# A change to a kernel

A Trainium2 kernel in raw Bass. Each change is traced through the code before it is run; then its result is given, and at the end why.

## The inputs

From the reference program:

~~~python
kernel_name = 'mk_adaln_d1_jaxref_r8_531f03'
~~~

The reference program's inputs, by name, type and shape:

~~~text
L0_attn_x: float32 [8, 512, 128]
L0_attn_ln1_g: float32 [128]
L0_attn_ln1_b: float32 [128]
L0_attn_ln2_g: float32 [128]
L0_attn_ln2_b: float32 [128]
L0_attn_att_time_mix: float32 [1, 1, 128]
L0_attn_att_combined_mix: float32 [1, 1, 128]
L0_attn_time_decay: float32 [128]
L0_attn_time_first: float32 [128]
L0_attn_Wk: float32 [128, 128]
L0_attn_Wv: float32 [128, 128]
L0_attn_Wr: float32 [128, 128]
L0_attn_Wo: float32 [128, 128]
L0_attn_ffn_time_mix: float32 [1, 1, 128]
L0_attn_ffn_combined_mix: float32 [1, 1, 128]
L0_attn_Fk: float32 [512, 128]
L0_attn_Fv: float32 [128, 512]
L0_attn_Fr: float32 [128, 128]
L0_ffn_w_router: float32 [16, 128]
L0_ffn_gate_up_proj: float32 [16, 128, 512]
L0_ffn_down_proj: float32 [16, 256, 128]
L0_ffn_w_gate: float32 [256, 128]
L0_ffn_w_up: float32 [256, 128]
L0_ffn_w_down: float32 [128, 256]
L0_c: float32 [8, 128]
L0_wmod: float32 [128, 768]
~~~

## The kernel

This version passes the check below. Parts that the changes do not touch are left out, as marked.

~~~python
import numpy as np
def program(nc, ins, out_t):
    import contextlib
    import concourse.bass as bass
    from concourse import mybir
    F32, I32, BF16 = mybir.dt.float32, mybir.dt.int32, mybir.dt.bfloat16
    ALU, ACT, AX = mybir.AluOpType, mybir.ActivationFunctionType, mybir.AxisListType
    NB, T, C = ins["x"].shape
    P = 128
    NT = T // P
    NTT = NB * NT
    H = ins["FkT"].shape[1]
    HC = H // P
    CHUNKS = (0, 2, 1, 3)
    E = ins["routerT"].shape[1]
    F = ins["gateT"].shape[1]
    FC = F // P
    NBLK = NTT + E - 1
    ROW = 2 * C + 4
    NUM = 2 * C
    ROOM = NB * T + P
    PADS = E * ROOM
    SPARE = NBLK - NTT
    LAG = 3
    DEPTH = 6
    EPS, KMAX = 1e-5, 60.0
    HALF = C // 2
    ctx = contextlib.ExitStack()
    with ctx:
        def sb(name, shape, dt=F32):
            return ctx.enter_context(nc.sbuf_tensor(name, shape, dt))
        ident = sb("ident", [P, P])
        ones_bf = sb("ones_bf", [P, P], BF16)
        before_bf = sb("before_bf", [P, P], BF16)
        vecs = sb("vecs", [P, 10])
        derived = sb("derived", [P, 12])
        modc = sb("modc", [P, 6, NB])
# ... lines 38 to 45 left out
        Wr = sb("Wr", [P, C])
        Wo = sb("Wo", [P, C])
        Fk = sb("Fk", [P, H])
        Fv = sb("Fv", [P, HC, C])
        Fr = sb("Fr", [P, C])
        Wg = sb("Wg", [P, F])
        Wu = sb("Wu", [P, F])
        Wd = sb("Wd", [P, FC, C])
        router = sb("router", [P, E])
        h2_all = sb("h2_all", [P, NB * T])
        x3_rows = sb("x3_rows", [P, NB, T])
        gb_rows = sb("gb_rows", [P, NB, C])
        Wd_gb = sb("Wd_gb", [P, 2, FC, C])
        rows = sb("rows", [P, NTT, ROW])
        top = sb("top", [P, NTT])
        slot_i = sb("slot_i", [P, NTT], I32)
        hot = sb("hot", [P, 2, NT * E], BF16)
        seen = sb("seen", [P, 2, E], BF16)
        room_bf = sb("room_bf", [P, E], BF16)
        cand = sb("cand", [P, NT * E])
        best = sb("best", [P, NT])
        slot_f = sb("slot_f", [P, NT])
        hotsum = sb("hotsum", [P, E])
        iota_e = sb("iota_e", [P, NT * E])
        room = sb("room", [P, E])
# ... lines 71 to 79 left out
        table = sb("table", [P, 2], I32)
        up_experts = sb("up_experts", [P, E, 2 * F])
        down_experts = sb("down_experts", [P, FC, E, C])
        WORK = 27 * (T + 8)
        work = sb("work", [P, WORK])
        at = [0]
        def carve(n):
            a = at[0]
            at[0] += n
            assert at[0] <= WORK, (at[0], WORK)
            return work[:, a:a + n]
        def flat(t):
            return t.rearrange("p j c -> p (j c)")
        def tiles(ap):
            return ap.rearrange("p (j c) -> p j c", c=C)
        xtok, ht = tiles(carve(T)), tiles(carve(T))
# ... lines 96 to 99 left out
        n3t, n4t = carve(T), carve(T)
        relus = [carve(T) for _ in range(HC)]
        h2w, x3w = carve(T), carve(T)
        stat = [carve(3 * NT).rearrange("p (j s) -> p j s", s=3) for _ in range(4)]
        rstd = [carve(NT) for _ in range(4)]
        shift = [carve(NT) for _ in range(4)]
        eexp = carve(NT)
        neghalf = sb("neghalf", [P, NT])
        one = sb("one", [P, 1])
        at[0] = 0
        sg = [[carve(T) for _ in range(FC)] for _ in range(2)]
        xb = [carve(ROW) for _ in range(DEPTH)]
        xbT = [carve(P) for _ in range(2)]
        sge = [carve(F) for _ in range(2)]
        acte = [carve(F) for _ in range(2)]
        aT = [carve(F) for _ in range(2)]
        yb = [carve(C) for _ in range(DEPTH)]
        number = [carve(1).bitcast(I32) for _ in range(DEPTH)]
        pad_row = sb("pad_row", [P, NUM])
        pad_id = sb("pad_id", [P, SPARE + E, ROW - NUM])
        bank = [ctx.enter_context(nc.psum_tensor(f"bank{n}", [P, 512], F32)) for n in range(8)]
        bR, bK, bV, bT2, bX2, bT3, bFK, bFK2 = range(8)
        bFV, bLG, bT1, bFR, bT4, bRT = bR, bK, bV, bT2, bX2, bT3
        shared_banks = ((bT1, bFR, bFK, bFK2), (bR, bK, bX2, bT3))
        def tok(n):
            return bank[n][:].rearrange("p (j c) -> p j c", c=C)
        sorted_rows = nc.dram_tensor("sorted_rows", [PADS + (SPARE + E) * P, ROW], F32, kind="Internal").ap()
        class Signal:
            def __init__(self, name, per, unit=1):
                self.sem = ctx.enter_context(nc.semaphore(name))
                self.per, self.unit = per, unit
            def after(self, i, part=None):
                return (i * self.per + (self.per if part is None else part)) * self.unit
        L_small = Signal("L_small", 2, 16)
        L_wmod = Signal("L_wmod", 1, 16)
        L_att = Signal("L_att", 5, 16)
        L_ffn = Signal("L_ffn", 3, 16)
        L_shared = Signal("L_shared", 4, 16)
        L_experts = Signal("L_experts", 3, 16)
        L_pads = Signal("L_pads", 2 + E, 16)
        K_pool = Signal("K_pool", 16)
        K_dve = Signal("K_dve", 32)
        K_act = Signal("K_act", 5)
        K_pe = Signal("K_pe", 1 + NB // 2)
        K_rows = Signal("K_rows", NB)
        K_gbm = Signal("K_gbm", 2)
        K_gb = Signal("K_gb", 2)
        L_gb = Signal("L_gb", NT, 16)
        A_x = Signal("A_x", 1, 16)
        A_xT = Signal("A_xT", 1, 16)
        A_st = [Signal(f"A_st{n}", NT // 2) for n in range(4)]
        A_rs = [Signal(f"A_rs{n}", 4) for n in range(4)]
# ... lines 152 to 187 left out
        B_hot = Signal("B_hot", 4)
        B_seen = Signal("B_seen", 2)
        B_rank = Signal("B_rank", 1)
        B_slot = Signal("B_slot", 3)
        B_table = Signal("B_table", 13)
        B_out = Signal("B_out", NT, 16)
        C_gu = Signal("C_gu", 2 * FC)
        C_sg = Signal("C_sg", FC)
        C_act = Signal("C_act", FC)
        C_dn = Signal("C_dn", 1)
        C_scale = Signal("C_scale", 1)
        C_base = Signal("C_base", 1)
        C_out = Signal("C_out", 1, 16)
        D_x = [Signal(f"D_x{q}", 1, 16) for q in range(DEPTH)]
        D_t = Signal("D_t", 1)
        D_xT = Signal("D_xT", 1)
        D_gu = Signal("D_gu", 1)
        D_sg = Signal("D_sg", 1)
        D_act = Signal("D_act", 1)
        D_at = Signal("D_at", 1)
        D_aT = Signal("D_aT", 1)
        D_dn = Signal("D_dn", 1)
        D_y = Signal("D_y", 2)
        D_out = [Signal(f"D_out{q}", 1, 16) for q in range(DEPTH)]
        g1, b1, g2, b2, tm1, cm1, tdec, tfirst, tm2, cm2 = (vecs[:, n:n + 1] for n in range(10))
        tg1, tb1, tg2, tb2, mA1, mA2, ed, eu, e_td, om1, om2, _ = (derived[:, n:n + 1] for n in range(12))
        SA, CA, GA, SB_, CB, GB = range(6)
        wmod = up_experts[:, 0:2, :].rearrange("p a b -> p (a b)")[:, 0:6 * C]
        scb = h2_all[:].rearrange("p (b c) -> p b c", c=T)[:, :, 0:P]
        def batch(n):
            return 0 <= n < NB
        def block_no(n):
            return 0 <= n < NBLK
        def span(b, n):
            return slice(b * n, (b + 1) * n)
        block = ctx.enter_context(nc.Block())
        @block.sync
        def _(sp):
            def tokens(t, b):
                return t[b].rearrange("(j p) c -> p j c", p=P)
            def load_x(b):
                if b:
                    sp.wait_ge(A_n1.sem, A_n1.after(b - 1))
                sp.dma_start(xtok, tokens(ins["x"], b)).then_inc(A_x.sem, 16)
            def load_xT(b):
                if b:
                    sp.wait_ge(A_x3.sem, A_x3.after(b - 1))
                sp.dma_start(xT, ins["xT"][:, span(b, T)]).then_inc(A_xT.sem, 16)
            def base_out(b):
                sp.wait_ge(C_base.sem, C_base.after(b))
                sp.dma_start(tokens(out_t[0:NB * T].rearrange("(b t) c -> b t c", b=NB), b), tiles(x3_rows[:, b])).then_inc(C_out.sem, 16)
            sp.dma_start(cT[:], ins["cT"]).then_inc(L_small.sem, 16)
            sp.dma_start(vecs[:], ins["vecs"]).then_inc(L_small.sem, 16)
            sp.dma_start(wmod, ins["wmod"]).then_inc(L_wmod.sem, 16)
            load_x(0)
            sp.dma_start(Wk[:], ins["WkT"]).then_inc(L_att.sem, 16)
            sp.dma_start(Wv[:], ins["WvT"]).then_inc(L_att.sem, 16)
            sp.dma_start(Wr[:], ins["WrT"]).then_inc(L_att.sem, 16)
            sp.dma_start(Wo[:], ins["WoT"]).then_inc(L_att.sem, 16)
            sp.dma_start(router[:], ins["routerT"]).then_inc(L_att.sem, 16)
            sp.dma_start(Fk[:], ins["FkT"]).then_inc(L_ffn.sem, 16)
            sp.dma_start(Fv[:], ins["FvT"].rearrange("(k p) c -> p k c", p=P)).then_inc(L_ffn.sem, 16)
            sp.dma_start(Fr[:], ins["FrT"]).then_inc(L_ffn.sem, 16)
            load_xT(0)
            load_x(1)
            sp.dma_start(Wg[:], ins["gateT"]).then_inc(L_shared.sem, 16)
            sp.dma_start(Wu[:], ins["upT"]).then_inc(L_shared.sem, 16)
            sp.dma_start(Wd[:], ins["downT"].rearrange("(k p) c -> p k c", p=P)).then_inc(L_shared.sem, 16)
            sp.dma_start(down_experts[:, 0], ins["down"][:, 0:P, :].rearrange("e p c -> p e c")).then_inc(L_shared.sem, 16)
            sp.dma_start(down_experts[:, 1], ins["down"][:, P:2 * P, :].rearrange("e p c -> p e c")).then_inc(L_experts.sem, 16)
            load_x(2)
            sp.wait_ge(K_rows.sem, K_rows.after(0))
            sp.dma_start(up_experts[:, 0:E // 2, :], ins["gate_up"][0:E // 2].rearrange("e p f -> p e f")).then_inc(L_experts.sem, 16)
            sp.dma_start(up_experts[:, E // 2:, :], ins["gate_up"][E // 2:].rearrange("e p f -> p e f")).then_inc(L_experts.sem, 16)
            sp.wait_ge(K_gb.sem, K_gb.after(0))
            for j in range(NT):
                sp.dma_start(rows[:].rearrange("p (b j) r -> p b j r", j=NT)[:, :, j, C:2 * C], gb_rows[:]).then_inc(L_gb.sem, 16)
            for s in range(LAG, NB):
                load_x(s)
                load_xT(s - LAG + 1)
            sp.wait_ge(K_pool.sem, K_pool.after(0))
            pads = sorted_rows[PADS:, :].rearrange("(k p) r -> p k r", p=P)
            sp.dma_start(pads[:, :, 0:NUM], pad_row[:].rearrange("p (o r) -> p o r", o=1).broadcast_to([P, SPARE + E, NUM])).then_inc(L_pads.sem, 16)
            sp.dma_start(pads[:, :, NUM:], pad_id[:]).then_inc(L_pads.sem, 16)
            for b in range(NB - LAG + 1, NB):
                load_xT(b)
            for b in range(NB // 2):
                base_out(b)
            sp.wait_ge(L_pads.sem, L_pads.after(0, 2))
            sp.wait_ge(B_table.sem, B_table.after(0, 1))
            for e in range(E):
                at_row = nc.s_assert_within(sp.value_load(pad_at[0:1, e:e + 1]), e * ROOM, (e + 1) * ROOM - P,
                                            skip_runtime_bounds_check_because="a count is at most NB * T")
                sp.dma_start(sorted_rows[bass.ds(at_row, P), :], sorted_rows[PADS + (SPARE + e) * P:PADS + (SPARE + e + 1) * P, :]).then_inc(L_pads.sem, 16)
            for b in range(NB // 2, NB):
                base_out(b)
            sp.wait_ge(B_table.sem, B_table.after(0))
            sp.wait_ge(L_pads.sem, L_pads.after(0))
            sp.wait_ge(B_out.sem, B_out.after(NB - 1))
            for j in range(NBLK):
                q, i = j % DEPTH, j // DEPTH
                at_row = nc.s_assert_within(sp.value_load(table[j:j + 1, 1:2]), 0, PADS + (SPARE - 1) * P,
                                            skip_runtime_bounds_check_because="the table makes it as min(row, last)")
                if i:
                    sp.wait_ge(D_y.sem, D_y.after(j - DEPTH))
                sp.dma_start(xb[q], sorted_rows[bass.ds(at_row, P), :]).then_inc(D_x[q].sem, 16)
            for q in range(DEPTH):
                sp.wait_ge(D_out[q].sem, D_out[q].after((NBLK - 1 - q) // DEPTH))
        @block.gpsimd
        def _(pool):
            K = K_pool.sem
            pool.memset(one[:], 1.0).then_inc(K, 1)
            pool.memset(ident[:], 0.0).then_inc(K, 1)
            pool.memset(neghalf[:], -0.5).then_inc(K, 1)
            pool.wait_ge(K, 3)
            pool.affine_select(out=ident[:], in_=ident[:], compare_op=ALU.not_equal, fill=1.0, base=0,
                               pattern=[[-1, P]], channel_multiplier=1).then_inc(K, 1)
            pool.memset(ones_bf[:], 1.0).then_inc(K, 1)
            pool.wait_ge(K, 5)
            pool.affine_select(out=before_bf[:], in_=ones_bf[:], compare_op=ALU.is_gt, fill=0.0, base=0,
                               pattern=[[1, P]], channel_multiplier=-1).then_inc(K, 1)
            pool.memset(pad_row[:], 0.0).then_inc(K, 1)
            pool.iota(pad_id[:].bitcast(I32), pattern=[[P, SPARE + E], [0, ROW - NUM]], base=NB * T, channel_multiplier=1).then_inc(K, 1)
            pool.iota(rows[:, :, NUM:NUM + 1].bitcast(I32), pattern=[[P, NTT], [1, 1]], base=0, channel_multiplier=1).then_inc(K, 1)
            pool.memset(rows[:, :, NUM + 1:ROW], 0.0).then_inc(K, 1)
# ... lines 313 to 317 left out
            S = B_const.sem
# ... lines 319 to 329 left out
            def rs(n, b):
                pool.wait_ge(A_st[n].sem, A_st[n].after(b))
                S = A_rs[n]
                pool.tensor_scalar(rstd[n], stat[n][:, :, 2], 1.0 / C, EPS, ALU.mult, ALU.add).then_inc(S.sem, 1)
                pool.wait_ge(S.sem, S.after(b, 1))
                pool.tensor_tensor(rstd[n], rstd[n], neghalf[:], ALU.pow).then_inc(S.sem, 1)
                pool.wait_ge(S.sem, S.after(b, 2))
                pool.tensor_scalar(shift[n], stat[n][:, :, 1], -1.0, None, ALU.mult).then_inc(S.sem, 1)
                pool.wait_ge(S.sem, S.after(b, 3))
                pool.tensor_tensor(shift[n], shift[n], rstd[n], ALU.mult).then_inc(S.sem, 1)
            def modulate(b):
                if b % 2 == 0:
                    pool.wait_ge(K_rows.sem, K_rows.after(0, None if b else 2))
                pool.wait_ge(A_n1.sem, A_n1.after(b))
                ca, sa = (t[:, b:b + 1, :].broadcast_to([P, NT, C]) for t in (ca_rows, sa_rows))
                pool.tensor_tensor(ht, ht, ca, ALU.mult).then_inc(A_mod.sem, 1)
                pool.wait_ge(A_mod.sem, A_mod.after(b, 1))
                pool.tensor_tensor(ht, ht, sa, ALU.add).then_inc(A_mod.sem, 1)
            def square(c, b):
                pool.wait_ge(A_relu.sem, A_relu.after(b, CHUNKS.index(c) + 1))
                pool.tensor_tensor(relus[c], relus[c], relus[c], ALU.mult).then_inc(A_sqp.sem, 1)
            def scatter(b):
                pool.wait_ge(A_rows.sem, A_rows.after(b))
                if b == 0:
                    pool.wait_ge(L_gb.sem, L_gb.after(0))
                pool.wait_ge(B_slot.sem, B_slot.after(b))
                for n in range(b * NT, (b + 1) * NT):
                    pool.indirect_dma_start(sorted_rows, bass.IndirectOffsetOnAxis(slot_i[:, n:n + 1], 0),
                                            rows[:, n, :], None).then_inc(B_out.sem, 16)
            for s in range(NB + LAG + 1):
                if batch(s - 1):
                    rs(1, s - 1)
                if batch(s - 3):
                    square(1, s - 3)
                    square(3, s - 3)
                if batch(s):
                    rs(0, s)
                if batch(s - 2):
                    rs(2, s - 2)
                if batch(s):
                    modulate(s)
                if batch(s - 3):
                    rs(3, s - 3)
                if batch(s - 4):
                    scatter(s - 4)
            for b in range(NB):
                if b >= 2:
                    pool.wait_ge(C_dn.sem, C_dn.after(b - 2))
                pool.tensor_tensor(Wd_gb[:, b % 2], Wd[:], gb_rows[:, b:b + 1, :].broadcast_to([P, FC, C]), ALU.mult).then_inc(C_scale.sem, 1)
            pool.wait_ge(C_out.sem, C_out.after(NB - 1))
            for j in range(NBLK):
                q = j % DEPTH
                pool.wait_ge(D_y.sem, D_y.after(j))
                pool.indirect_dma_start(out_t, bass.IndirectOffsetOnAxis(number[q], 0), yb[q], None,
                                        compute_op=ALU.add).then_inc(D_out[q].sem, 16)
        @block.vector
        def _(dve):
            def stats(n, b, src):
                S = A_st[n]
                for j in range(0, NT, 2):
                    dve.bn_stats(stat[n][:, j:j + 2].rearrange("p j s -> p (j s)"),
                                 src[:, j:j + 2].rearrange("p j c -> p c j")).then_inc(S.sem, 1)
            K = K_dve.sem
            dve.wait_ge(L_small.sem, L_small.after(0))
            dve.wait_ge(K_act.sem, 1)
            dve.tensor_scalar(sc[:], sc[:], 1.0, None, ALU.add).then_inc(K, 1)
            dve.wait_ge(K, 1)
            dve.reciprocal(sc[:], sc[:]).then_inc(K, 1)
            dve.wait_ge(K, 2)
            dve.tensor_tensor(sc[:], sc[:], cT[:], ALU.mult).then_inc(K, 1)
            dve.wait_ge(K, 3)
            dve.tensor_copy(scb, sc[:].rearrange("p (b o) -> p b o", o=1).broadcast_to([P, NB, P])).then_inc(K, 1)
            dve.wait_ge(K_act.sem, 4)
            dve.tensor_scalar(om1, tm1, -1.0, 1.0, ALU.mult, ALU.add).then_inc(K, 1)
# ... lines 404 to 416 left out
            dve.wait_ge(K, 15)
            dve.tensor_scalar(decay[:], decay[:], ed, None, ALU.mult).then_inc(K, 1)
            dve.wait_ge(A_x.sem, A_x.after(0))
            stats(0, 0, xtok)
# ... lines 421 to 423 left out
            for n in (CA, CB):
                dve.tensor_scalar(modc[:, n], modc[:, n], 1.0, None, ALU.add).then_inc(K, 1)
            k = 19
            for n, s in ((GA, small[:, 0:2 * NB]), (GB, small[:, 2 * NB:4 * NB])):
                sign, mag = s[:, 0:NB], s[:, NB:2 * NB]
                dve.tensor_scalar(sign, modc[:, n], 0.0, 2.0, ALU.is_ge, ALU.mult).then_inc(K, 1)
                dve.wait_ge(K, k + 1)
                dve.tensor_scalar(sign, sign, -1.0, None, ALU.add).then_inc(K, 1)
                dve.tensor_scalar(mag, modc[:, n], -1.0, None, ALU.mult).then_inc(K, 1)
                dve.wait_ge(K, k + 3)
                dve.tensor_tensor(mag, mag, modc[:, n], ALU.max).then_inc(K, 1)
                dve.wait_ge(K, k + 4)
                dve.tensor_scalar(mag, mag, 0.25, None, ALU.max).then_inc(K, 1)
                dve.wait_ge(K, k + 5)
                dve.tensor_tensor(modc[:, n], mag, sign, ALU.mult).then_inc(K, 1)
                k += 6
            dve.wait_ge(L_att.sem, L_att.after(0))
            dve.tensor_scalar(Wo[:], Wo[:], 0.5, None, ALU.mult).then_inc(K, 1)
            dve.wait_ge(K, K_dve.after(0))
            dve.wait_ge(K_pool.sem, K_pool.after(0))
            def norm1_stats(b):
                dve.wait_ge(A_x.sem, A_x.after(b))
                stats(0, b, xtok)
            def norm2_stats(b):
                dve.wait_ge(A_mod.sem, A_mod.after(b))
                stats(1, b, ht)
            def mix1(b):
                dve.wait_ge(A_x1.sem, A_x1.after(b))
                dve.scalar_tensor_tensor(xm, x1p[:, 0:T], mA1, xm, ALU.mult, ALU.add).then_inc(A_mix.sem, 1)
                dve.wait_ge(A_mix.sem, A_mix.after(b, 1))
                dve.scalar_tensor_tensor(xm[HALF:], x1p[HALF:, 2:T + 2], cm1[HALF:], xm[HALF:], ALU.mult, ALU.add).then_inc(A_mix.sem, 1)
            def mix2(b):
                dve.wait_ge(A_x2.sem, A_x2.after(b))
                dve.scalar_tensor_tensor(xm2, x2p[:, 0:T], mA2, xm2, ALU.mult, ALU.add).then_inc(A_mix2.sem, 1)
                dve.wait_ge(A_mix2.sem, A_mix2.after(b, 1))
                dve.scalar_tensor_tensor(xm2[HALF:], x2p[HALF:, 2:T + 2], cm2[HALF:], xm2[HALF:], ALU.mult, ALU.add).then_inc(A_mix2.sem, 1)
            def clamp(b):
                dve.wait_ge(A_kv.sem, A_kv.after(b, 1))
                dve.tensor_scalar(ek, bank[bK][:], KMAX, None, ALU.min).then_inc(A_cl.sem, 1)
            def wkv(b):
                S = A_wkv
# ... lines 465 to 479 left out
            def norm3_stats(b):
                dve.wait_ge(A_wo.sem, A_wo.after(b))
                stats(2, b, tok(bX2))
            def residual(b):
                S = A_x3
                dve.wait_ge(A_th.sem, A_th.after(b))
                dve.wait_ge(A_fv.sem, A_fv.after(b))
                dve.wait_ge(A_xT.sem, A_xT.after(b))
                dve.scalar_tensor_tensor(er2, er2, 1.0, bank[bFV][:], ALU.add, ALU.mult).then_inc(S.sem, 1)
                dve.wait_ge(S.sem, S.after(b, 1))
                dve.scalar_tensor_tensor(er2, er2, 0.5, x2p[:, 1:T + 1], ALU.mult, ALU.add).then_inc(S.sem, 1)
                dve.wait_ge(S.sem, S.after(b, 2))
                dve.scalar_tensor_tensor(x3w, er2, modc[:, GA, b:b + 1], xT, ALU.mult, ALU.add).then_inc(S.sem, 1)
            def norm4_stats(b):
                dve.wait_ge(A_t3.sem, A_t3.after(b))
                stats(3, b, tok(bT3))
            def top_logit(b):
                dve.wait_ge(A_lg.sem, A_lg.after(b))
                lg = bank[bLG][:, 0:NT * E].rearrange("p (j e) -> p j e", e=E)
                dve.tensor_reduce(top[:, span(b, NT)], lg, AX.X, ALU.max).then_inc(A_top.sem, 1)
            def by_tile(t):
                return t.rearrange("p (j e) -> p j e", e=E)
            def over(t):
                return t.rearrange("p (j o) -> p j o", o=1).broadcast_to([P, NT, E])
            def chosen(b):
                S = B_hot
                dve.wait_ge(A_top.sem, A_top.after(b))
                dve.tensor_tensor(by_tile(cand[:]), by_tile(bank[bLG][:, 0:NT * E]), over(top[:, span(b, NT)]), ALU.is_equal).then_inc(S.sem, 1)
                dve.wait_ge(S.sem, S.after(b, 1))
                dve.tensor_tensor(cand[:], cand[:], iota_e[:], ALU.mult).then_inc(S.sem, 1)
                dve.wait_ge(S.sem, S.after(b, 2))
                dve.tensor_reduce(best[:], by_tile(cand[:]), AX.X, ALU.max).then_inc(S.sem, 1)
                dve.wait_ge(S.sem, S.after(b, 3))
                dve.tensor_tensor(by_tile(hot[:, b % 2]), by_tile(iota_e[:]), over(best[:]), ALU.is_equal).then_inc(S.sem, 1)
            def seen_so_far(b):
                S = B_seen
                dve.wait_ge(B_hot.sem, B_hot.after(b))
                dve.tensor_reduce(hotsum[:], by_tile(hot[:, b % 2]).rearrange("p j e -> p e j"), AX.X, ALU.add).then_inc(S.sem, 1)
                dve.wait_ge(S.sem, S.after(b, 1))
                dve.tensor_tensor(seen[:, (b + 1) % 2], seen[:, b % 2], hotsum[:], ALU.add).then_inc(S.sem, 1)
            def slots(b):
                S = B_slot
                dve.wait_ge(B_rank.sem, B_rank.after(b))
                dve.tensor_tensor(cand[:], bank[bRT][:, 0:NT * E], hot[:, b % 2], ALU.mult).then_inc(S.sem, 1)
                dve.wait_ge(S.sem, S.after(b, 1))
                dve.tensor_reduce(slot_f[:], by_tile(cand[:]), AX.X, ALU.add).then_inc(S.sem, 1)
                dve.wait_ge(S.sem, S.after(b, 2))
                dve.tensor_copy(slot_i[:, span(b, NT)], slot_f[:]).then_inc(S.sem, 1)
            def scored_rows(b):
                S = A_rows
                dve.wait_ge(A_es.sem, A_es.after(b))
                dve.tensor_scalar(eexp, eexp, 1.0, None, ALU.add).then_inc(S.sem, 1)
                dve.wait_ge(S.sem, S.after(b, 1))
                dve.reciprocal(eexp, eexp).then_inc(S.sem, 1)
                dve.wait_ge(S.sem, S.after(b, 2))
                dve.wait_ge(A_rt.sem, A_rt.after(b))
                dve.tensor_tensor(rows[:, span(b, NT), 0:C], tok(bRT),
                                  eexp.rearrange("p (j o) -> p j o", o=1).broadcast_to([P, NT, C]), ALU.mult).then_inc(S.sem, 1)
            dve.wait_ge(B_const.sem, B_const.after(0))
            for s in range(NB + LAG):
# ... lines 540 to 564 left out
            def shared_act(b):
                q = b % 2
                for c in range(FC):
                    dve.wait_ge(C_sg.sem, C_sg.after(b, c + 1))
                    dve.wait_ge(C_gu.sem, C_gu.after(b, FC + c + 1))
                    dve.tensor_tensor(sg[q][c], sg[q][c], bank[shared_banks[q][FC + c]][:], ALU.mult).then_inc(C_act.sem, 1)
            def shared_base(b):
                dve.wait_ge(C_dn.sem, C_dn.after(b))
                dve.tensor_tensor(x3_rows[:, b], bank[shared_banks[b % 2][0]][:], x3_rows[:, b], ALU.add).then_inc(C_base.sem, 1)
            shared_act(0)
            slots(NB - 1)
            S = B_table.sem
            counts = bank[bRT][:, NT * E:(NT + 1) * E]
            dve.tensor_tensor(pad_at[:], counts[0:1], room[0:1], ALU.add).then_inc(S, 1)
            dve.tensor_scalar(count_i[:], counts, float(P - 1), None, ALU.add).then_inc(S, 1)
            dve.wait_ge(S, 2)
            dve.tensor_scalar(count_i[:], count_i[:], P.bit_length() - 1, None, ALU.logical_shift_right).then_inc(S, 1)
            dve.wait_ge(S, 3)
            dve.tensor_copy(nblk[:], count_i[:]).then_inc(S, 1)
# ... lines 584 to 586 left out
            dve.wait_ge(S, 6)
            dve.tensor_scalar(past[:], bend[:], block_id[:], None, ALU.is_le).then_inc(S, 1)
            dve.wait_ge(S, 7)
            dve.tensor_tensor(skip[:], skip[:], past[:], ALU.mult).then_inc(S, 1)
            dve.tensor_reduce(passed[:, 0:1], past[:], AX.X, ALU.add).then_inc(S, 1)
            dve.wait_ge(S, 9)
            dve.tensor_reduce(passed[:, 1:2], skip[:], AX.X, ALU.add).then_inc(S, 1)
            dve.tensor_scalar(table[:, 0:1], passed[:, 0:1], float(E - 1), None, ALU.min).then_inc(S, 1)
            dve.wait_ge(S, 10)
            dve.scalar_tensor_tensor(passed[:, 1:2], block_id[:], float(P), passed[:, 1:2], ALU.mult, ALU.add).then_inc(S, 1)
            dve.wait_ge(S, 12)
            dve.tensor_scalar(table[:, 1:2], passed[:, 1:2], float(PADS + (SPARE - 1) * P), None, ALU.min).then_inc(S, 1)
            shared_base(0)
            shared_act(1)
            shared_base(1)
            for b in range(2, NB, 2):
                shared_act(b)
                shared_act(b + 1)
                shared_base(b)
                shared_base(b + 1)
            def expert_act(j):
                q = j % DEPTH
                dve.wait_ge(D_sg.sem, D_sg.after(j))
                dve.tensor_tensor(acte[j % 2], sge[j % 2], bank[2 + j % 2][:, F:2 * F], ALU.mult).then_inc(D_act.sem, 1)
            def expert_aT(j):
                dve.wait_ge(D_at.sem, D_at.after(j))
                dve.tensor_copy(aT[j % 2], bank[4 + j % 2][:, 0:F]).then_inc(D_aT.sem, 1)
            def expert_y(j):
                q = j % DEPTH
                if j >= DEPTH:
                    dve.wait_ge(D_out[q].sem, D_out[q].after(j // DEPTH - 1))
                dve.tensor_copy(number[q], xb[q][:, NUM:NUM + 1].bitcast(I32)).then_inc(D_y.sem, 1)
                dve.wait_ge(D_dn.sem, D_dn.after(j))
                dve.tensor_tensor(yb[q], bank[6 + j % 2][:, 0:C], xb[q][:, C:2 * C], ALU.mult).then_inc(D_y.sem, 1)
            for s in range(NBLK + 3):
                if block_no(s - 2):
                    expert_aT(s - 2)
                if block_no(s - 1):
                    expert_act(s - 1)
                if block_no(s - 3):
                    expert_y(s - 3)
        @block.scalar
        def _(act):
            K = K_act.sem
            act.wait_ge(L_small.sem, L_small.after(0))
            act.activation(sc[:], cT[:], ACT.Exp, scale=-1.0).then_inc(K, 1)
            act.activation(e_td, tdec, ACT.Exp).then_inc(K, 1)
            act.wait_ge(K, 2)
            act.activation(eu, tfirst, ACT.Exp).then_inc(K, 1)
# ... lines 636 to 638 left out
            def modulation_rows(n):
                act.wait_ge(K_pe.sem, 2 + n)
                v = bank[1 + n][:].rearrange("p (b m c) -> p b m c", b=2, m=2)
                act.copy(sa_rows[:, 2 * n:2 * n + 2, :], v[:, :, 0]).then_inc(K_rows.sem, 1)
                act.activation(ca_rows[:, 2 * n:2 * n + 2, :], v[:, :, 1], ACT.Identity, bias=one[:]).then_inc(K_rows.sem, 1)
            modulation_rows(0)
            def gb_copy(n):
                act.wait_ge(K_gbm.sem, n + 1)
                act.copy(gb_rows[:, n * NT:(n + 1) * NT, :], tok(5 + n)).then_inc(K_gb.sem, 1)
            def norm_rows(done, n, b, src, dst):
                act.wait_ge(A_rs[n].sem, A_rs[n].after(b))
                for j in range(NT):
                    act.activation(dst[:, j * C:(j + 1) * C], src[:, j * C:(j + 1) * C], ACT.Identity,
                                   bias=shift[n][:, j:j + 1], scale=rstd[n][:, j:j + 1]).then_inc(done.sem, 1)
            def x1(b):
                act.wait_ge(A_t1.sem, A_t1.after(b))
                if b:
                    act.wait_ge(A_wo.sem, A_wo.after(b - 1))
                act.activation(x1p[:, 1:T + 1], bank[bT1][:], ACT.Identity, bias=b1, scale=g1).then_inc(A_x1.sem, 1)
                act.activation(xm, bank[bT1][:], ACT.Identity, bias=tb1, scale=tg1).then_inc(A_x1.sem, 1)
            def tanh_r(b):
                act.wait_ge(A_r.sem, A_r.after(b))
                if b:
                    act.wait_ge(A_wkv.sem, A_wkv.after(b - 1))
                act.activation(er, bank[bR][:], ACT.Tanh, scale=0.5).then_inc(A_tanh.sem, 1)
            def exp_k(b):
                act.wait_ge(A_cl.sem, A_cl.after(b))
                act.activation(ek, ek, ACT.Exp).then_inc(A_exp.sem, 1)
            def x2(b):
                act.wait_ge(A_t2.sem, A_t2.after(b))
                act.activation(x2p[:, 1:T + 1], bank[bT2][:], ACT.Identity, bias=b2, scale=g2).then_inc(A_x2.sem, 1)
                act.activation(xm2, bank[bT2][:], ACT.Identity, bias=tb2, scale=tg2).then_inc(A_x2.sem, 1)
            def tanh_r2(b):
                act.wait_ge(A_fr.sem, A_fr.after(b))
                act.activation(er2, bank[bFR][:], ACT.Tanh, scale=0.5).then_inc(A_th.sem, 1)
            def relu(c, b):
                k = CHUNKS.index(c)
                act.wait_ge(A_fk.sem, A_fk.after(b, k + 1))
                act.activation(relus[c], bank[(bFK, bFK2)[k % 2]][:], ACT.Relu).then_inc(A_relu.sem, 1)
            def square(c, b):
                act.wait_ge(A_relu.sem, A_relu.after(b, CHUNKS.index(c) + 1))
                act.activation(relus[c], relus[c], ACT.Square).then_inc(A_sqa.sem, 1)
            def keep_x3(b):
                act.wait_ge(A_st[3].sem, A_st[3].after(b))
                act.copy(x3_rows[:, b], bank[bT3][:]).then_inc(A_keep.sem, 1)
            def h2(b):
                act.wait_ge(A_t4.sem, A_t4.after(b))
                s, t = modc[:, CB, b:b + 1], modc[:, SB_, b:b + 1]
                act.activation(h2w, bank[bT4][:], ACT.Identity, bias=t, scale=s).then_inc(A_h2.sem, 1)
                act.activation(h2_all[:, span(b, T)], bank[bT4][:], ACT.Identity, bias=t, scale=s).then_inc(A_h2.sem, 1)
            def exp_top(b):
                act.wait_ge(A_top.sem, A_top.after(b))
                act.activation(eexp, top[:, span(b, NT)], ACT.Exp, scale=-1.0).then_inc(A_es.sem, 1)
# ... lines 692 to 729 left out
            def shared_silu(b):
                q = b % 2
                if b >= 2:
                    act.wait_ge(C_dn.sem, C_dn.after(b - 2))
                for c in range(FC):
                    act.wait_ge(C_gu.sem, C_gu.after(b, c + 1))
                    act.activation(sg[q][c], bank[shared_banks[q][c]][:], ACT.Silu).then_inc(C_sg.sem, 1)
            act.wait_ge(A_rows.sem, A_rows.after(NB - 1))
            for b in range(NB):
                shared_silu(b)
            def expert_xT(j):
                act.wait_ge(D_t.sem, D_t.after(j))
                act.copy(xbT[j % 2], bank[j % 2][:, 0:P]).then_inc(D_xT.sem, 1)
            def expert_silu(j):
                act.wait_ge(D_gu.sem, D_gu.after(j))
                act.activation(sge[j % 2], bank[2 + j % 2][:, 0:F], ACT.Silu).then_inc(D_sg.sem, 1)
            for s in range(NBLK + 1):
                if block_no(s):
                    expert_xT(s)
                if block_no(s - 1):
                    expert_silu(s - 1)
        @block.tensor
        def _(pe):
            def mm(out, w, x, start=True, stop=True):
                return pe.matmul(out, w, x, start=start, stop=stop)
            def turn(out, src):
                for j in range(NT):
                    last = pe.transpose(out[:, j * P:(j + 1) * P], src[:, j * P:(j + 1) * P], ident[:])
                return last
            pe.wait_ge(K_dve.sem, 4)
            pe.wait_ge(L_wmod.sem, L_wmod.after(0))
            for n in range(6):
                last = mm(bank[0][:, n * NB:(n + 1) * NB], wmod[:, n * C:(n + 1) * C], sc[:])
            last.then_inc(K_pe.sem, 1)
            for b in range(NB):
                last = mm(bank[1 + b // 2][:, b % 2 * 2 * C:(b % 2 + 1) * 2 * C], scb[:, b], wmod[:, 0:2 * C])
                if b % 2:
                    last.then_inc(K_pe.sem, 1)
            pe.wait_ge(K_pool.sem, K_pool.after(0))
            pe.wait_ge(K_rows.sem, K_rows.after(0))
            pe.wait_ge(K_dve.sem, K_dve.after(0))
            for b in range(NB):
                last = mm(bank[5 + b // NT][:, b % NT * C:(b % NT + 1) * C], modc[:, GB, b:b + 1].broadcast_to([P, P]), ident[:])
                if b % NT == NT - 1:
                    last.then_inc(K_gbm.sem, 1)
            pe.wait_ge(L_att.sem, L_att.after(0))
            pe.wait_ge(L_ffn.sem, L_ffn.after(0))
            pe.wait_ge(L_small.sem, L_small.after(0))
            def t1(b):
                pe.wait_ge(A_n2.sem, A_n2.after(b))
                if b:
                    pe.wait_ge(A_wkv.sem, A_wkv.after(b - 1, 1))
                turn(bank[bT1], flat(ht)).then_inc(A_t1.sem, 1)
            def key1(b):
                pe.wait_ge(A_mix.sem, A_mix.after(b))
                mm(bank[bK][:], Wk[:], xm).then_inc(A_kv.sem, 1)
            def value1(b):
                mm(bank[bV][:], Wv[:], xm).then_inc(A_kv.sem, 1)
            def gate1(b):
                mm(bank[bR][:], Wr[:], xm).then_inc(A_r.sem, 1)
            def wo(b):
                pe.wait_ge(A_wkv.sem, A_wkv.after(b))
                for j in range(NT):
                    o, c = bank[bX2][:, j * P:(j + 1) * P], slice(j * P, (j + 1) * P)
                    pe.matmul(o, x1p[:, 1 + j * P:1 + (j + 1) * P], ident[:], start=True, stop=False, is_transpose=True)
                    last = mm(o, num[:, c], Wo[:], start=False)
                last.then_inc(A_wo.sem, 1)
            def t2(b):
                pe.wait_ge(A_n3.sem, A_n3.after(b))
                turn(bank[bT2], n3t).then_inc(A_t2.sem, 1)
            def key2(k, b):
                c = CHUNKS[k]
                if k == 0:
                    pe.wait_ge(A_mix2.sem, A_mix2.after(b))
                elif k >= 2:
                    pe.wait_ge(A_relu.sem, A_relu.after(b, k - 1))
                mm(bank[(bFK, bFK2)[k % 2]][:], Fk[:, c * P:(c + 1) * P], xm2).then_inc(A_fk.sem, 1)
            def gate2(b):
                mm(bank[bFR][:], Fr[:], xm2).then_inc(A_fr.sem, 1)
            def values2(b, *chunks):
                for c in chunks:
                    done = A_sqa if c % 2 == 0 else A_sqp
                    pe.wait_ge(done.sem, done.after(b, c // 2 + 1))
                    mm(bank[bFV][:], Fv[:, c], relus[c], start=c == 0, stop=c == HC - 1).then_inc(A_fv.sem, 1)
            def t3(b):
                pe.wait_ge(A_x3.sem, A_x3.after(b))
                if b:
                    pe.wait_ge(B_slot.sem, B_slot.after(b - 1, 1))
                turn(bank[bT3], x3w).then_inc(A_t3.sem, 1)
            def t4(b):
                pe.wait_ge(A_n4.sem, A_n4.after(b))
                turn(bank[bT4], n4t).then_inc(A_t4.sem, 1)
            def route(b):
                pe.wait_ge(A_h2.sem, A_h2.after(b))
                for j in range(NT):
                    last = mm(bank[bLG][:, j * E:(j + 1) * E], h2w[:, j * P:(j + 1) * P], router[:])
                last.then_inc(A_lg.sem, 1)
            def back(b):
                turn(bank[bRT], h2w).then_inc(A_rt.sem, 1)
            def rank(b):
# ... lines 830 to 838 left out
                if b == NB - 1:
                    last = mm(bank[bRT][:, NT * E:(NT + 1) * E], ones_bf[:], seen[:, NB % 2])
                last.then_inc(B_rank.sem, 1)
            def shared_up(b):
                q = b % 2
                if b >= 2:
                    pe.wait_ge(C_base.sem, C_base.after(b - 2))
                h = h2_all[:, span(b, T)]
                for n, w in enumerate((Wg, Wu)):
                    for c in range(FC):
                        mm(bank[shared_banks[q][n * FC + c]][:], w[:, c * P:(c + 1) * P], h).then_inc(C_gu.sem, 1)
            def shared_down(b):
                q = b % 2
                pe.wait_ge(C_act.sem, C_act.after(b))
                pe.wait_ge(C_scale.sem, C_scale.after(b))
                for j in range(NT):
                    for c in range(FC):
                        last = mm(bank[shared_banks[q][0]][:, j * C:(j + 1) * C], sg[q][c][:, j * P:(j + 1) * P], Wd_gb[:, q, c],
                                  start=c == 0, stop=c == FC - 1)
                last.then_inc(C_dn.sem, 1)
            for s in range(NB + LAG):
                if batch(s - 2):
                    key2(0, s - 2)
                if s - 3 == NB - 1:
                    pe.wait_ge(L_shared.sem, L_shared.after(0))
                    shared_up(0)
                if batch(s - 3):
                    t4(s - 3)
                if batch(s - 2):
                    key2(1, s - 2)
# ... lines 869 to 907 left out
            def row_in(j):
                q = j % DEPTH
                pe.wait_ge(D_x[q].sem, D_x[q].after(j // DEPTH))
                pe.transpose(bank[j % 2][:, 0:P], xb[q][:, 0:P], ident[:]).then_inc(D_t.sem, 1)
            def expert_of(j):
                e = pe.value_load(table[j:j + 1, 0:1])
                return nc.s_assert_within(e, 0, E - 1, skip_runtime_bounds_check_because="the sorting makes it as min(count, E-1)")
            def gate_up(j, e):
                pe.wait_ge(D_xT.sem, D_xT.after(j))
                mm(bank[2 + j % 2][:], xbT[j % 2], up_experts[:, bass.ds(e, 1), :].rearrange("p o f -> p (o f)")).then_inc(D_gu.sem, 1)
            def turn_act(j):
                pe.wait_ge(D_act.sem, D_act.after(j))
                for c in range(FC):
                    last = pe.transpose(bank[4 + j % 2][:, c * P:(c + 1) * P], acte[j % 2][:, c * P:(c + 1) * P], ident[:])
                last.then_inc(D_at.sem, 1)
            def down(j, e):
                pe.wait_ge(D_aT.sem, D_aT.after(j))
                if j >= 2:
                    pe.wait_ge(D_y.sem, D_y.after(j - 2))
                for c in range(FC):
                    last = mm(bank[6 + j % 2][:, 0:C], aT[j % 2][:, c * P:(c + 1) * P],
                              down_experts[:, c, bass.ds(e, 1), :].rearrange("p o f -> p (o f)"), start=c == 0, stop=c == FC - 1)
                last.then_inc(D_dn.sem, 1)
            pe.wait_ge(C_base.sem, C_base.after(NB - 1))
            for s in range(NBLK + 4):
                if block_no(s - 1):
# ... lines 934 to 944 left out
def kernel(**inputs):
# ... lines 946 to 948 left out
    def t(name):
        return np.ascontiguousarray(np.asarray(inputs[name]).T)
# ... lines 951 to 970 left out
    ins = {n: nc.dram_tensor(f"in_{n}", a.shape, mybir.dt.float32, kind="ExternalInput").ap() for n, a in arrays.items()}
    out_t = nc.dram_tensor("out_t", (nb * nt + (2 * ne - 1) * 128, c), mybir.dt.float32, kind="ExternalOutput").ap()
# ... lines 973 to 976 left out
~~~

## The check

Each version is built for the chip and then run in the instruction-level simulator with its race detector on. The run must end, and the outputs must be finite and agree with the reference within bounds. A version can fail by a data race, a semaphore race, a deadlock, NaN or inf, wrong values, a read of memory that it has not written, or a refusal by the build. The simulator fills memory that was never written with NaN and refuses most reads of bytes that still belong to an earlier tile.

## Change 1, to the kernel above

~~~diff
--- before.py
+++ after.py
@@ -22,7 +22,8 @@
     PADS = E * ROOM
     SPARE = NBLK - NTT
     LAG = 3
-    DEPTH = 6
+    DEPTH = 8
+    LEAD = 3
     EPS, KMAX = 1e-5, 60.0
     HALF = C // 2
     ctx = contextlib.ExitStack()
@@ -55,7 +56,7 @@
         h2_all = sb("h2_all", [P, NB * T])
         x3_rows = sb("x3_rows", [P, NB, T])
         gb_rows = sb("gb_rows", [P, NB, C])
-        Wd_gb = sb("Wd_gb", [P, 2, FC, C])
+        Wd_gb = sb("Wd_gb", [P, NB, FC, C])
         rows = sb("rows", [P, NTT, ROW])
         top = sb("top", [P, NTT])
         slot_i = sb("slot_i", [P, NTT], I32)
@@ -113,6 +114,7 @@
         sge = [carve(F) for _ in range(2)]
         acte = [carve(F) for _ in range(2)]
         aT = [carve(F) for _ in range(2)]
+        xbase = [carve(C) for _ in range(DEPTH)]
         yb = [carve(C) for _ in range(DEPTH)]
         number = [carve(1).bitcast(I32) for _ in range(DEPTH)]
         pad_row = sb("pad_row", [P, NUM])
@@ -124,6 +126,7 @@
         def tok(n):
             return bank[n][:].rearrange("p (j c) -> p j c", c=C)
         sorted_rows = nc.dram_tensor("sorted_rows", [PADS + (SPARE + E) * P, ROW], F32, kind="Internal").ap()
+        sorted_base = nc.dram_tensor("sorted_base", [PADS + SPARE * P, C], F32, kind="Internal").ap()
         class Signal:
             def __init__(self, name, per, unit=1):
                 self.sem = ctx.enter_context(nc.semaphore(name))
@@ -136,7 +139,7 @@
         L_ffn = Signal("L_ffn", 3, 16)
         L_shared = Signal("L_shared", 4, 16)
         L_experts = Signal("L_experts", 3, 16)
-        L_pads = Signal("L_pads", 2 + E, 16)
+        L_pads = Signal("L_pads", 3 + 2 * E, 16)
         K_pool = Signal("K_pool", 16)
         K_dve = Signal("K_dve", 32)
         K_act = Signal("K_act", 5)
@@ -197,8 +200,9 @@
         C_dn = Signal("C_dn", 1)
         C_scale = Signal("C_scale", 1)
         C_base = Signal("C_base", 1)
-        C_out = Signal("C_out", 1, 16)
+        C_out = Signal("C_out", NT, 16)
         D_x = [Signal(f"D_x{q}", 1, 16) for q in range(DEPTH)]
+        D_base = [Signal(f"D_base{q}", 1, 16) for q in range(DEPTH)]
         D_t = Signal("D_t", 1)
         D_xT = Signal("D_xT", 1)
         D_gu = Signal("D_gu", 1)
@@ -207,7 +211,7 @@
         D_at = Signal("D_at", 1)
         D_aT = Signal("D_aT", 1)
         D_dn = Signal("D_dn", 1)
-        D_y = Signal("D_y", 2)
+        D_y = Signal("D_y", 3)
         D_out = [Signal(f"D_out{q}", 1, 16) for q in range(DEPTH)]
         g1, b1, g2, b2, tm1, cm1, tdec, tfirst, tm2, cm2 = (vecs[:, n:n + 1] for n in range(10))
         tg1, tb1, tg2, tb2, mA1, mA2, ed, eu, e_td, om1, om2, _ = (derived[:, n:n + 1] for n in range(12))
@@ -233,9 +237,6 @@
                 if b:
                     sp.wait_ge(A_x3.sem, A_x3.after(b - 1))
                 sp.dma_start(xT, ins["xT"][:, span(b, T)]).then_inc(A_xT.sem, 16)
-            def base_out(b):
-                sp.wait_ge(C_base.sem, C_base.after(b))
-                sp.dma_start(tokens(out_t[0:NB * T].rearrange("(b t) c -> b t c", b=NB), b), tiles(x3_rows[:, b])).then_inc(C_out.sem, 16)
             sp.dma_start(cT[:], ins["cT"]).then_inc(L_small.sem, 16)
             sp.dma_start(vecs[:], ins["vecs"]).then_inc(L_small.sem, 16)
             sp.dma_start(wmod, ins["wmod"]).then_inc(L_wmod.sem, 16)
@@ -269,28 +270,42 @@
             pads = sorted_rows[PADS:, :].rearrange("(k p) r -> p k r", p=P)
             sp.dma_start(pads[:, :, 0:NUM], pad_row[:].rearrange("p (o r) -> p o r", o=1).broadcast_to([P, SPARE + E, NUM])).then_inc(L_pads.sem, 16)
             sp.dma_start(pads[:, :, NUM:], pad_id[:]).then_inc(L_pads.sem, 16)
+            sp.dma_start(sorted_base[PADS:, :].rearrange("(k p) c -> p k c", p=P),
+                         pad_row[:, 0:C].rearrange("p (o c) -> p o c", o=1).broadcast_to([P, SPARE, C])).then_inc(L_pads.sem, 16)
             for b in range(NB - LAG + 1, NB):
                 load_xT(b)
-            for b in range(NB // 2):
-                base_out(b)
-            sp.wait_ge(L_pads.sem, L_pads.after(0, 2))
+            sp.wait_ge(L_pads.sem, L_pads.after(0, 3))
             sp.wait_ge(B_table.sem, B_table.after(0, 1))
             for e in range(E):
                 at_row = nc.s_assert_within(sp.value_load(pad_at[0:1, e:e + 1]), e * ROOM, (e + 1) * ROOM - P,
                                             skip_runtime_bounds_check_because="a count is at most NB * T")
                 sp.dma_start(sorted_rows[bass.ds(at_row, P), :], sorted_rows[PADS + (SPARE + e) * P:PADS + (SPARE + e + 1) * P, :]).then_inc(L_pads.sem, 16)
-            for b in range(NB // 2, NB):
-                base_out(b)
+                sp.dma_start(sorted_base[bass.ds(at_row, P), :], pad_row[:, 0:C]).then_inc(L_pads.sem, 16)
             sp.wait_ge(B_table.sem, B_table.after(0))
             sp.wait_ge(L_pads.sem, L_pads.after(0))
             sp.wait_ge(B_out.sem, B_out.after(NB - 1))
-            for j in range(NBLK):
-                q, i = j % DEPTH, j // DEPTH
-                at_row = nc.s_assert_within(sp.value_load(table[j:j + 1, 1:2]), 0, PADS + (SPARE - 1) * P,
-                                            skip_runtime_bounds_check_because="the table makes it as min(row, last)")
-                if i:
+            def block_row(j):
+                return nc.s_assert_within(sp.value_load(table[j:j + 1, 1:2]), 0, PADS + (SPARE - 1) * P,
+                                          skip_runtime_bounds_check_because="the table makes it as min(row, last)")
+            def load_rows(j):
+                q = j % DEPTH
+                at_row = block_row(j)
+                if j >= DEPTH:
                     sp.wait_ge(D_y.sem, D_y.after(j - DEPTH))
                 sp.dma_start(xb[q], sorted_rows[bass.ds(at_row, P), :]).then_inc(D_x[q].sem, 16)
+            def load_base(j):
+                q = j % DEPTH
+                at_row = block_row(j)
+                if j >= DEPTH:
+                    sp.wait_ge(D_y.sem, D_y.after(j - DEPTH))
+                sp.dma_start(xbase[q], sorted_base[bass.ds(at_row, P), :]).then_inc(D_base[q].sem, 16)
+            for j in range(LEAD):
+                load_rows(j)
+            sp.wait_ge(C_out.sem, C_out.after(NB - 1))
+            for j in range(NBLK):
+                if block_no(j + LEAD):
+                    load_rows(j + LEAD)
+                load_base(j)
             for q in range(DEPTH):
                 sp.wait_ge(D_out[q].sem, D_out[q].after((NBLK - 1 - q) // DEPTH))
         @block.gpsimd
@@ -348,6 +363,11 @@
             def square(c, b):
                 pool.wait_ge(A_relu.sem, A_relu.after(b, CHUNKS.index(c) + 1))
                 pool.tensor_tensor(relus[c], relus[c], relus[c], ALU.mult).then_inc(A_sqp.sem, 1)
+            def scale_down(b):
+                if b == 0:
+                    pool.wait_ge(L_shared.sem, L_shared.after(0))
+                    pool.wait_ge(K_gb.sem, K_gb.after(0))
+                pool.tensor_tensor(Wd_gb[:, b], Wd[:], gb_rows[:, b:b + 1, :].broadcast_to([P, FC, C]), ALU.mult).then_inc(C_scale.sem, 1)
             def scatter(b):
                 pool.wait_ge(A_rows.sem, A_rows.after(b))
                 if b == 0:
@@ -372,16 +392,17 @@
                     rs(3, s - 3)
                 if batch(s - 4):
                     scatter(s - 4)
+                if batch(s - 1):
+                    scale_down(s - 1)
             for b in range(NB):
-                if b >= 2:
-                    pool.wait_ge(C_dn.sem, C_dn.after(b - 2))
-                pool.tensor_tensor(Wd_gb[:, b % 2], Wd[:], gb_rows[:, b:b + 1, :].broadcast_to([P, FC, C]), ALU.mult).then_inc(C_scale.sem, 1)
-            pool.wait_ge(C_out.sem, C_out.after(NB - 1))
+                pool.wait_ge(C_base.sem, C_base.after(b))
+                for j in range(NT):
+                    pool.indirect_dma_start(sorted_base, bass.IndirectOffsetOnAxis(slot_i[:, b * NT + j:b * NT + j + 1], 0),
+                                            x3_rows[:, b, j * C:(j + 1) * C], None).then_inc(C_out.sem, 16)
             for j in range(NBLK):
                 q = j % DEPTH
                 pool.wait_ge(D_y.sem, D_y.after(j))
-                pool.indirect_dma_start(out_t, bass.IndirectOffsetOnAxis(number[q], 0), yb[q], None,
-                                        compute_op=ALU.add).then_inc(D_out[q].sem, 16)
+                pool.indirect_dma_start(out_t, bass.IndirectOffsetOnAxis(number[q], 0), yb[q], None).then_inc(D_out[q].sem, 16)
         @block.vector
         def _(dve):
             def stats(n, b, src):
@@ -608,9 +629,6 @@
                 q = j % DEPTH
                 dve.wait_ge(D_sg.sem, D_sg.after(j))
                 dve.tensor_tensor(acte[j % 2], sge[j % 2], bank[2 + j % 2][:, F:2 * F], ALU.mult).then_inc(D_act.sem, 1)
-            def expert_aT(j):
-                dve.wait_ge(D_at.sem, D_at.after(j))
-                dve.tensor_copy(aT[j % 2], bank[4 + j % 2][:, 0:F]).then_inc(D_aT.sem, 1)
             def expert_y(j):
                 q = j % DEPTH
                 if j >= DEPTH:
@@ -618,9 +636,10 @@
                 dve.tensor_copy(number[q], xb[q][:, NUM:NUM + 1].bitcast(I32)).then_inc(D_y.sem, 1)
                 dve.wait_ge(D_dn.sem, D_dn.after(j))
                 dve.tensor_tensor(yb[q], bank[6 + j % 2][:, 0:C], xb[q][:, C:2 * C], ALU.mult).then_inc(D_y.sem, 1)
+                dve.wait_ge(D_y.sem, D_y.after(j, 2))
+                dve.wait_ge(D_base[q].sem, D_base[q].after(j // DEPTH))
+                dve.tensor_tensor(yb[q], yb[q], xbase[q], ALU.add).then_inc(D_y.sem, 1)
             for s in range(NBLK + 3):
-                if block_no(s - 2):
-                    expert_aT(s - 2)
                 if block_no(s - 1):
                     expert_act(s - 1)
                 if block_no(s - 3):
@@ -743,7 +762,12 @@
             def expert_silu(j):
                 act.wait_ge(D_gu.sem, D_gu.after(j))
                 act.activation(sge[j % 2], bank[2 + j % 2][:, 0:F], ACT.Silu).then_inc(D_sg.sem, 1)
-            for s in range(NBLK + 1):
+            def expert_aT(j):
+                act.wait_ge(D_at.sem, D_at.after(j))
+                act.copy(aT[j % 2], bank[4 + j % 2][:, 0:F]).then_inc(D_aT.sem, 1)
+            for s in range(NBLK + 2):
+                if block_no(s - 2):
+                    expert_aT(s - 2)
                 if block_no(s):
                     expert_xT(s)
                 if block_no(s - 1):
@@ -853,7 +877,7 @@
                 pe.wait_ge(C_scale.sem, C_scale.after(b))
                 for j in range(NT):
                     for c in range(FC):
-                        last = mm(bank[shared_banks[q][0]][:, j * C:(j + 1) * C], sg[q][c][:, j * P:(j + 1) * P], Wd_gb[:, q, c],
+                        last = mm(bank[shared_banks[q][0]][:, j * C:(j + 1) * C], sg[q][c][:, j * P:(j + 1) * P], Wd_gb[:, b, c],
                                   start=c == 0, stop=c == FC - 1)
                 last.then_inc(C_dn.sem, 1)
             for s in range(NB + LAG):
~~~

### Trace

1. Hunks in order.
 - DEPTH 6→8, LEAD=3: ring slots `xb`, `yb`, `number`, D_x, D_out.
 - `Wd_gb` gets NB slots.
 - `xbase` is carved from `work`; `sorted_base` is new in DRAM.
 - L_pads per 3+2E, C_out per NT, D_base new, D_y per 3.
 - sp: `base_out` removed, pads for `sorted_base` added, loads split into `load_rows`/`load_base`.
 - pool: `scale_down` moves into the main loop, base rows are scattered to `sorted_base`, and the final scatter loses its add.
 - dve: `expert_aT` removed, third D_y op added.
 - act: `expert_aT` added.
 - pe: `Wd_gb[:, b, c]`.

2. Shapes. `tok` and `turn` fill a 512-column bank, so T=512, C=128, NT=4. Four `shared_banks` entries give FC=2, F=256. `gb_copy` on banks 5 and 6 gives NB=8, NTT=32. ROW=260. Second carve, in words: sg 2048, xb 8·260=2080 (to 4128), xbT 256, sge/acte/aT 512 each (to 5920), xbase 1024, yb 1024, number 8: 7976 of 14040, so the assert holds. `Wd_gb` grows 2 KiB→8 KiB; a full total cannot be formed because declarations are left out.

3. Does an early `xb` load hit live first-phase data? `load_rows(0..2)` now runs before the shared phase ends, where all eight `base_out` waits used to come first. It touches words 2048..2827; `sg` ends at 2047. The first-phase tenants there finish before `B_out.after(NB - 1)`: that scatter waits A_rows(7) and B_slot(7), and these follow route, back, residual and the norms of batch 7. The sp waits for B_out, B_table and L_pads stand before the loads.

4. L_pads. Three initial DMAs give 48, matching `after(0, 3)`. Then 2 per expert, total 16(3+2E)=`after(0)`. `pad_row` is written before `K_pool.after(0)`, which sp awaits. The DRAM view `(k p) c -> p k c` steps partitions only on the DRAM side, and the SBUF source keeps partitions in dim 0.

5. Is every row of `sorted_base` that is read also written? A block reads 128 rows from `table`. Token rows come from the C_out scatters with the same `slot_i` column b·NT+j as `rows`. The tail after a count comes from the 128 zero rows at `pad_at`. Spare blocks read at most PADS+(SPARE-1)·P+127, inside PADS+SPARE·P, which the third DMA zeroes. The per-expert zeros start at e·ROOM+count, above every token slot of e, so they do not overlap the scatters. Before the first `load_base` sp waits L_pads full and C_out = 8·4·16 = 512, the exact count of 32 DMAs.

6. Values. `x3_rows[:, b, j*C:(j+1)*C]` holds token b·T+j·P+p, the token of `rows[:, n]`. Result: down·gb + base. Each token has one slot, so a plain write to `out_t` covers it once. Pads carry ids NB·T and up, in the 2E-1 extra blocks. Is an id repeated across blocks? Used blocks number at least NTT, leaving at most SPARE unused ones, each with its own spare rows. With no accumulate, the scatter writes disjoint rows and needs no C_out wait of its own.

7. D_y. dve increments: number, multiply, add. Block 0: the wait for 2 comes before the add, and the total is 3. Block 8: the wait is 26, total 27. The add's read of `yb[q]` follows the multiply's completion, which a same-engine read needs: the Trainium skill's Vector page says the DRAIN alone does not make a read-after-write safe. Pool waits `D_y.after(j)`, all three. `number[q]` and `yb[q]` reuse waits D_out of block j-8.

8. sp ring. Trip j=0 loads rows 3 and base 0; j=5 loads rows 8 after D_y(0)=3, whose base was loaded at trip 0; the last trips skip `load_rows`. Base 8 also waits D_y(0). No cycle: rows j+3 need block j-5 only. D_base[q] has one DMA in flight. Final D_out: with E=8, say, NBLK=39, q=6 gives 4 and q=7 gives 3, matching five and four uses.

9. `number` copy reads `xb[q]` before its D_dn wait. `expert_act(j)` earlier on dve waits D_sg(j), reached through D_gu, D_xT, D_t, D_x. Closed without the removed D_at wait.

10. `scale_down(0)` at pool s=1 waits L_shared=64 and K_gb=2. The L_shared DMAs are issued after `load_x(1)`, which needs only A_n1(0), from rs(0,0) at s=0. K_gb needs act's two `gb_copy` calls; pe does their matmuls before `t1(0)`. Where act calls `gb_copy` is left out. A cycle would need it behind a batch's rs(1,1) or rs(2,0) result. Nothing printed places it there. gb slots are distinct, so dropping the C_dn wait loses nothing, and pe waits C_scale(b).

11. `expert_aT` on act, PSUM→SBUF fp32, legal. Does `turn_act(j)` overwrite bank 4+j%2 too early? It waits D_act(j), after D_sg(j), from silu(j) at act s=j+1, which follows aT(j-1) in that queue. Reads of j-2 are done. `acte[j%2]`: D_sg(j) follows aT(j-1), hence D_at(j-1), hence turn(j-2) since matmuls complete in order.

12. Deadlock on act? Order at s: aT(s-2), xT(s), silu(s-1). xT(j) now waits for turn_act(j-2). gate_up(j) needs xT(j), so pe must issue turn_act(j-2) before gate_up(j). gate_up(j) overwrites bank 2+j%2, read by expert_act(j-2), and only waiting D_act(j-2) first (in turn_act) orders that in the passing code. So that order holds.

13. `aT[j%2]` written by act aT(j) against the read in down(j-2). Formerly dve's expert_y(j-2), with its D_dn wait, came before aT(j). Now act has only D_at(j). That covers down(j-2) when pe issues it before turn_act(j). The pe loop body is left out (only `range(NBLK + 4)` and the first `if` show), so this order cannot be read. A staggering with turn(j) ahead of down(j-2) would race; one with down three trips back is safe. This is the riskiest spot.

14. Weighing. The printed lines show all counts, coverage and rings consistent. For a pass the riskiest new access is act's `aT[j % 2]` write, ordered by `act.wait_ge(D_at.sem, D_at.after(j))` if pe has issued down(j-2) by then; next is the early K_gb wait. The forecast is a pass, with a data race on `aT` as the main alternative.

Verdict before the run: it passes the check (chance of passing: 66 in 100).

### Result

The version passed the check.

## Why change 1 passed

A near version produced NaN or inf:

~~~text
NonfiniteError: sorted_base has 9088 nan elements, 55.46875%
~~~

From that version to this one:

~~~diff
--- before.py
+++ after.py
@@ -127,5 +127,5 @@
             return bank[n][:].rearrange("p (j c) -> p j c", c=C)
         sorted_rows = nc.dram_tensor("sorted_rows", [PADS + (SPARE + E) * P, ROW], F32, kind="Internal").ap()
-        sorted_base = nc.dram_tensor("sorted_base", [PADS + (SPARE + E) * P, C], F32, kind="Internal").ap()
+        sorted_base = nc.dram_tensor("sorted_base", [PADS + SPARE * P, C], F32, kind="Internal").ap()
         class Signal:
             def __init__(self, name, per, unit=1):
@@ -140,5 +140,5 @@
         L_shared = Signal("L_shared", 4, 16)
         L_experts = Signal("L_experts", 3, 16)
-        L_pads = Signal("L_pads", 2 + E, 16)
+        L_pads = Signal("L_pads", 3 + 2 * E, 16)
         K_pool = Signal("K_pool", 16)
         K_dve = Signal("K_dve", 32)
@@ -271,7 +271,9 @@
             sp.dma_start(pads[:, :, 0:NUM], pad_row[:].rearrange("p (o r) -> p o r", o=1).broadcast_to([P, SPARE + E, NUM])).then_inc(L_pads.sem, 16)
             sp.dma_start(pads[:, :, NUM:], pad_id[:]).then_inc(L_pads.sem, 16)
+            sp.dma_start(sorted_base[PADS:, :].rearrange("(k p) c -> p k c", p=P),
+                         pad_row[:, 0:C].rearrange("p (o c) -> p o c", o=1).broadcast_to([P, SPARE, C])).then_inc(L_pads.sem, 16)
             for b in range(NB - LAG + 1, NB):
                 load_xT(b)
-            sp.wait_ge(L_pads.sem, L_pads.after(0, 2))
+            sp.wait_ge(L_pads.sem, L_pads.after(0, 3))
             sp.wait_ge(B_table.sem, B_table.after(0, 1))
             for e in range(E):
@@ -279,4 +281,5 @@
                                             skip_runtime_bounds_check_because="a count is at most NB * T")
                 sp.dma_start(sorted_rows[bass.ds(at_row, P), :], sorted_rows[PADS + (SPARE + e) * P:PADS + (SPARE + e + 1) * P, :]).then_inc(L_pads.sem, 16)
+                sp.dma_start(sorted_base[bass.ds(at_row, P), :], pad_row[:, 0:C]).then_inc(L_pads.sem, 16)
             sp.wait_ge(B_table.sem, B_table.after(0))
             sp.wait_ge(L_pads.sem, L_pads.after(0))
~~~

The change makes every block read 128 rows of `sorted_base`, whether or not tokens fill them. The scatters from `x3_rows` write only the rows named in `slot_i`. Any partly filled last block of an expert therefore reads rows that no token owns.

Those rows are written by `sp.dma_start(sorted_base[bass.ds(at_row, P), :], pad_row[:, 0:C])`, one 128-row zero block per expert from its count on. The unused blocks are covered by the zero DMA into `sorted_base[PADS:, :]`. `L_pads = Signal("L_pads", 3 + 2 * E, 16)` counts both kinds, and `sp.wait_ge(L_pads.sem, L_pads.after(0))` stands before the loads.

The near version lacks both kinds of write. Its message counts 9088 NaN elements as 55.46875%, so the access covers 16384 elements, which is 128 rows of 128. 9088 is 71 whole rows, leaving 57 written ones. That fits one `load_base` of a partly filled block. The load is likely, since the message names only the tensor. The deciding rule is the checker's: memory never written holds NaN.

The printed code sends tail rows to ids from `base=NB * T` on, beyond the token rows. What stale bytes there would do on a chip is not run.

The trace in hindsight. Step 5 decided it: it asked whether every row read from `sorted_base` is written, and named the zero rows at `pad_at` and the third DMA. Step 4 counted 48 and 16(3+2E) correctly. 

Step 14 ranked the `aT[j % 2]` write and the early `K_gb` wait as the riskiest places, rather than the tails that the near run shows. Steps 12 and 13 rest on the left-out tensor loop, step 12 inferring its order from the passing code. Step 10 rests on the unseen place of the `gb_copy` calls. The pass reports no race on `aT` and no deadlock at the `K_gb` wait in the simulator. It settles nothing about the chip.

To carry over. When a change adds a second buffer that is filled by a scatter and read back in fixed 128-row blocks, check that the unfilled tails and the spare blocks are written in that buffer too, and that their DMAs are counted in the wait before the first read.
